# A change to a kernel

A Trainium2 kernel in raw Bass. Each change is traced through the code before it is run; then its result is given, and at the end why.

## The inputs

From the reference program:

~~~python
kernel_name = 'mk_adj_preln_d2_adj_512_629f0f'
~~~

The reference program's inputs, by name, type and shape:

~~~text
x: float32 [128, 128, 512]
adj: float32 [128, 128, 128]
L0_gnn_Wq: float32 [512, 512]
L0_gnn_bq: float32 [512]
L0_gnn_Wk: float32 [512, 512]
L0_gnn_bk: float32 [512]
L0_gnn_Wv: float32 [512, 512]
L0_gnn_bv: float32 [512]
L0_gnn_Wo: float32 [512, 512]
L0_gnn_bo: float32 [512]
L1_gnn_W: float32 [512, 512]
L1_gnn_a: float32 [1024, 1]
~~~

## The kernel

This version passes the check below. Parts that the changes do not touch are left out, as marked.

~~~python
from contextlib import ExitStack
import concourse.bass as bass
from concourse import mybir
ALU = mybir.AluOpType
ACT = mybir.ActivationFunctionType
F32 = mybir.dt.float32
F16 = mybir.dt.float16
BF16 = mybir.dt.bfloat16
I32 = mybir.dt.int32
AX_X = mybir.AxisListType.X
ABSMAX = bass.bass_isa.ReduceOp.max
NORM_BITS = 10
PROD_BITS = 19
PROB_BITS = 14
WEIGHT_TOP = 14
EPS = 1e-5
ALPHA = 0.2
NEG_INF = -9000000000000000.0
MATRICES = "kvqo1"
TURNS = 4
FIRST_SLOT, LOOP_SLOT = -4, 5
def preln_gnn_two_layers(nc, x, adj, Wq, bq, Wk, bk, Wv, bv, Wo, bo, W1, a, out):
    B, S, E = x.shape
    P = 128
    H, D = 8, 64
    C = E // P
    HC = H // C
    assert S == P and E == 512 and H * D == E
    SCORE_SCALE = float(D) ** -0.5 * 2.0
    loops = (B - 6 - LOOP_SLOT) // TURNS
    AFTER = LOOP_SLOT + loops * TURNS
    LAST = B + 4
    ctx = ExitStack()
    with ctx:
        def sb(name, shape, dt=F32):
            return ctx.enter_context(nc.sbuf_tensor(name, shape, dt))
        def bank(name, n=1):
            return ctx.enter_context(nc.psum_tensor(name, [P, n * 512], F32))
        def sem(name):
            return ctx.enter_context(nc.semaphore(name))
        ident = sb("ident", [P, P])
        ident_b = sb("ident_b", [P, P], BF16)
        minus_half = sb("minus_half", [P, 1])
        w_raw = sb("w_raw", [P, 3, C, E])
        wT_hi = {m: sb(f"w{m}T_hi", [P, C, E], F16) for m in MATRICES}
        wT_lo = {m: sb(f"w{m}T_lo", [P, C, E], F16) for m in MATRICES}
        largest = sb("largest", [P, 2, 7])
        power = sb("power", [P, 7])
        scale = sb("scale", [P, 7])
        inverse = sb("inverse", [P, 7])
        bound = sb("bound", [P, 2])
        undo = sb("undo", [P, 6])
        bq_col = sb("bq_col", [P, C])
        bk_col = sb("bk_col", [P, C])
        b_scaled = sb("b_scaled", [P, 2, C])
        bv_row = sb("bv_row", [P, E])
        bo_row = sb("bo_row", [P, E])
        bo_v_col = sb("bo_v_col", [P, C])
        bo_all = sb("bo_all", [P, E])
        a_row = sb("a_row", [P, 2, E])
        scrap = sb("scrap", [P, E])
# ... lines 62 to 64 left out
        barred = sb("barred", [P, TURNS, S], BF16)
        stats = sb("stats", [P, 2, 6])
        mean_var = sb("mean_var", [P, 2, 2])
        var_eps = sb("var_eps", [P, 2])
        rstd = sb("rstd", [P, 2])
        shift = sb("shift", [P, 2])
# ... lines 71 to 90 left out
        x2 = sb("x2", [P, TURNS, E])
        h2 = sb("h2", [P, E])
        h2_parts = sb("h2_parts", [P, 2, 2, E], F16)
        h2T = sb("h2T", [P, 2, 2, C, S], F16)
        wh_hi = sb("wh_hi", [P, 2, E], F16)
        wh_lo = sb("wh_lo", [P, 2, E], F16)
        wh1 = sb("wh1", [P, 1])
        wh2 = sb("wh2", [P, 2])
        edge = sb("edge", [P, S])
        leaky = sb("leaky", [P, S])
        masked_edge = sb("masked_edge", [P, S])
        att = sb("att", [P, S])
        att_stat = sb("att_stat", [P, 4])
        att_hi = sb("att_hi", [P, S], F16)
        att_lo = sb("att_lo", [P, S], F16)
        exp_h = sb("exp_h", [P, E])
        elu_h = sb("elu_h", [P, 2, E])
        y = sb("y", [P, 2, E])
        ps_s = bank("ps_scores", 2)
        ps_qk = (bank("ps_qk_a"), bank("ps_qk_b"))
        ps_v = bank("ps_v_edge")
        ps_wh = bank("ps_whh")
        ps_o = bank("ps_o")
        ps_d = bank("ps_ctx_hout")
        edge_ps = ps_v[:, 0:S]
        barredT_ps = ps_v[:, 256:256 + S // 2].bitcast(BF16)
        w_in = [sem(f"w{m}_in") for m in MATRICES]
        bias_columns_in = sem("bias_columns_in")
        wo_bias_in = sem("wo_bias_in")
        a_in = sem("a_in")
        ident_made = sem("ident_made")
        largest_part = sem("largest_part")
# ... lines 123 to 132 left out
        bo_all_made = sem("bo_all_made")
# ... lines 134 to 175 left out
        stats2 = sem("stats2")
# ... lines 177 to 179 left out
        shift2 = sem("shift2")
# ... lines 181 to 184 left out
        wh_psum = sem("wh_psum")
        wh_hi_made = sem("wh_hi_made")
        wh_lo_made = sem("wh_lo_made")
        wh1_made = sem("wh1_made")
        wh2_made = sem("wh2_made")
        edge_psum = sem("edge_psum")
        edge_made = sem("edge_made")
        leaky_made = sem("leaky_made")
        edge_masked = sem("edge_masked")
        att_max = sem("att_max")
        att_exp = sem("att_exp")
        att_inv = sem("att_inv")
        att_scaled = sem("att_scaled")
        att_hi_made = sem("att_hi_made")
        att_lo_made = sem("att_lo_made")
        hout_psum = sem("hout_psum")
        exp_h_made = sem("exp_h_made")
        exp_h_less_1 = sem("exp_h_less_1")
        elu_made = sem("elu_made")
        y_made = sem("y_made")
        class Counts:
            def __init__(self, engine):
                self.engine, self.turn, self.known = engine, None, {}
            def __call__(self, n, each=TURNS):
                if self.turn is None:
                    return n
                if (n, each) not in self.known:
                    self.known[n, each] = self.engine.snap(self.turn * each + n)
                return self.known[n, each]
            def run(self, slot, before=None):
                for t in range(FIRST_SLOT, LOOP_SLOT):
                    if before:
                        before(t)
                    slot(t)
                with self.engine.Fori(0, loops) as self.turn:
                    self.known = {}
                    for t in range(LOOP_SLOT, LOOP_SLOT + TURNS):
                        slot(t)
                self.turn = None
                for t in range(AFTER, LAST):
                    slot(t)
        def has(u):
            return 0 <= u < B
        TURNED = {-3: (0,), -2: (1, 2), -1: (3,)}
        SPLIT = {-3: (0,), -2: (1, 2), 0: (3,), 1: (4,)}
        W_RING = 5
        def w_psum(k):
            return (ps_o[:], ps_d[:], ps_s[:, :E], ps_s[:, E:], ps_wh[:])[k % W_RING]
        def stacks(t):
            if t % 2 == 0:
                return ((k_hi_hi, 0), (k_hi_hi, D)), ((k_lo_lo, 0), (k_lo_lo, D))
            return ((q_hi_lo, 0),), ((q_hi_lo, D),)
        COPIES = HC * sum(len(part) for t in range(2) for part in stacks(t))
        HALVES = slice(0, H // 2), slice(H // 2, H)
        def pair_ahead(t):
            return (t // 2 + 1) * 2 in range(B)
# ... lines 241 to 244 left out
            def load_w(j):
                if j >= 3:
                    sp.wait_ge(w_lo_part, C * (j - 2))
                w = (Wk, Wv, Wq, Wo, W1)[j]
                sp.dma_start(w_raw[:, j % 3], w.rearrange("(c p) e -> p c e", p=P)).then_inc(w_in[j], 16)
# ... lines 250 to 258 left out
            def before(t):
                if t == -2:
                    for dst, src in ((bv_row, bv), (bo_row, bo)):
                        sp.dma_start(dst[:], src.rearrange("(a d) -> a d", a=1).to_broadcast([P, E]))\
                          .then_inc(wo_bias_in, 16)
                    for half in range(2):
                        sp.dma_start(a_row[:, half],
                                     a[half * E:(half + 1) * E].rearrange("d a -> a d").to_broadcast([P, E]))\
                          .then_inc(a_in, 16)
                if t in (-3, -2):
                    load_w(t + 6)
            def slot(t):
                u = t - 1
                if has(u):
                    sp.wait_ge(p_hi_made, n(2 * (u + 1), 2 * TURNS))
                    sp.wait_ge(p_lo_made, n(2 * (u + 1), 2 * TURNS))
                u = t + 7
                if has(u):
                    at = u if n.turn is None else n.turn * TURNS + u
                    sp.dma_start(x_norm[:, u % TURNS], x[bass.ds(at, 1)].rearrange("a p d -> (a p) d"))\
                      .then_inc(x_norm_in[u % TURNS], 16)
                u = t - 1
                if has(u):
                    sp.dma_start_transpose(pT[:].rearrange("p l h s -> p (l h) s"),
                                           p_parts[:].rearrange("p l h s -> p (l h s)")).then_inc(p_turned, 16)
                u = t - 2
                if has(u):
                    sp.wait_ge(h2_hi_made, n(u + 1))
                    sp.wait_ge(h2_lo_made, n(u + 1))
                u = t + 2
                if has(u):
                    at = u if n.turn is None else n.turn * TURNS + u
                    sp.dma_start(adj_sb[:, u % TURNS], adj[bass.ds(at, 1)].rearrange("a p d -> (a p) d"))\
                      .then_inc(adj_in[u % TURNS], 16)
                u = t - 2
                if has(u):
                    sp.dma_start_transpose(h2T[:, u % 2].rearrange("p h c s -> p (h c) s"),
                                           h2_parts[:, u % 2].rearrange("p h e -> p (h e)"))\
                      .then_inc(h2_turned[u % 2], 16)
                u = t - 4
                if has(u):
                    sp.wait_ge(y_made, n(u + 1))
                    at = u if n.turn is None else n.turn * TURNS + u
                    sp.dma_start(out[bass.ds(at, 1)].rearrange("a p d -> (a p) d"), y[:, u % 2])\
                      .then_inc(y_out[u % 2], 16)
                u = t + 4
                if has(u):
                    sp.wait_ge(h1_hi_made, n(u + 1))
                    sp.wait_ge(h1_lo_made, n(u + 1))
                u = t + 2
                if has(u):
                    at = u if n.turn is None else n.turn * TURNS + u
                    sp.dma_start(x_res[:, u % TURNS], x[bass.ds(at, 1)].rearrange("a p d -> (a p) d"))\
                      .then_inc(x_res_in[u % TURNS], 16)
                u = t + 4
                if has(u):
                    s0 = (u % 2) * S
                    sp.dma_start_transpose(h1T[:, u // 2 % 2, :, :, s0:s0 + S].rearrange("p h c s -> p (h c) s"),
                                           h1_parts[:, u % 2].rearrange("p h e -> p (h e)"))\
                      .then_inc(h1_turned[u % 2], 16)
                if pair_ahead(t):
                    buf = (t // 2 + 1) % 2
                    for part, made, places in zip((qk_hi, qk_lo), (qk_b_hi_made, qk_b_lo_made), stacks(t)):
                        sp.wait_ge(made, n(t + 3))
                        for stack, row in places:
                            for r in range(HC):
                                sp.dma_start(stack[row:row + D, buf, r], part[r * D:(r + 1) * D, t % 2])\
                                  .then_inc(qk_stacked[buf], 16)
# ... lines 327 to 330 left out
        def _(pool):
            n = Counts(pool)
            nc.gpsimd.memset(ident[:], 0.0).then_inc(ident_made, 1)
            nc.gpsimd.memset(minus_half[:], -0.5).then_inc(ident_made, 1)
            pool.wait_ge(ident_made, 2)
            nc.gpsimd.affine_select(out=ident[:], in_=ident[:], compare_op=ALU.not_equal, fill=1.0, base=0,
                                    pattern=[[-1, P]], channel_multiplier=1).then_inc(ident_made, 1)
            pool.wait_ge(ident_made, 3)
            nc.gpsimd.tensor_copy(ident_b[:], ident[:]).then_inc(ident_made, 1)
            def before(t):
                for j in (0,) if t == -4 else (j + 1 for j in SPLIT.get(t, ()) if j < 4):
                    pool.wait_ge(largest_part, j + 1)
                    nc.gpsimd.partition_all_reduce(largest[:, 1, j:j + 1], largest[:, 0, j:j + 1], P, ABSMAX)\
                      .then_inc(largest_all, 1)
                    if j == 0:
                        pool.wait_ge(bias_largest_part, 2)
                        nc.gpsimd.partition_all_reduce(largest[:, 1, 5:7], largest[:, 0, 5:7], P, ABSMAX)\
                          .then_inc(bias_largest_all, 1)
            def low_part(t, f0, hi_made, done):
                pool.wait_ge(hi_made, n(t + 3))
                if t >= 0:
                    pool.wait_ge(qk_stacked[t // 2 % 2], n(16 * COPIES * (t // 2 // 2 + 1), 16 * COPIES))
                nc.gpsimd.tensor_tensor(qk_lo[:, t % 2, f0:f0 + 2], qk[:, f0:f0 + 2], qk_hi[:, t % 2, f0:f0 + 2],
                                        ALU.subtract).then_inc(done, 1)
            def slot(t):
                u = t + 4
                if has(u):
                    pool.wait_ge(var1, n(u + 1))
                    if u >= 1:
                        pool.wait_ge(h1_made, n(u))
                    nc.gpsimd.tensor_tensor(rstd[:, 0:1], var_eps[:, 0:1], minus_half[:], ALU.pow).then_inc(rstd1, 1)
                u = t - 1
                if has(u):
                    if u == 0:
                        pool.wait_ge(bo_all_made, 1)
                    pool.wait_ge(x_res_in[u % TURNS], n(16 * (u // TURNS + 1), 16))
                    nc.gpsimd.tensor_tensor(x_res[:, u % TURNS], x_res[:, u % TURNS], bo_all[:], ALU.add)\
                      .then_inc(x_plus_b, 1)
                if pair_ahead(t):
                    low_part(t, 0, qk_a_hi_made, qk_a_lo_made)
                    low_part(t, 2, qk_b_hi_made, qk_b_lo_made)
                u = t
                if has(u):
                    pool.wait_ge(inv_scaled, n(u + 1))
                    for heads in HALVES:
                        nc.gpsimd.tensor_tensor(probs[:, u % 2, heads], probs[:, u % 2, heads],
                                                row_inv_scaled[:, u % 2, heads].unsqueeze(2)
                                                .to_broadcast([P, H // 2, S]), ALU.mult).then_inc(probs_made, 1)
                    for j, heads in enumerate(HALVES):
                        pool.wait_ge(p_hi_made, n(2 * u + j + 1, 2 * TURNS))
                        nc.gpsimd.tensor_tensor(p_parts[:, 1, heads], probs[:, u % 2, heads], p_parts[:, 0, heads],
                                                ALU.subtract).then_inc(p_lo_made, 1)
                u = t - 1
                if has(u):
                    pool.wait_ge(var2, n(u + 1))
                    if u >= 1:
                        pool.wait_ge(h2_made, n(u))
                    nc.gpsimd.tensor_tensor(rstd[:, 1:2], var_eps[:, 1:2], minus_half[:], ALU.pow).then_inc(rstd2, 1)
                u = t - 3
                if has(u):
                    if u >= 2:
                        pool.wait_ge(y_out[u % 2], n(16 * (u // 2), 32))
                    pool.wait_ge(elu_made, n(u + 1))
                    nc.gpsimd.tensor_tensor(y[:, u % 2], elu_h[:, u % 2], x2[:, u % TURNS], ALU.add)\
                      .then_inc(y_made, 1)
            n.run(slot, before)
        @block.tensor
        def _(pe):
            n = Counts(pe)
            pe.wait_ge(ident_made, 4)
            def before(t):
                for j in TURNED.get(t, ()):
                    pe.wait_ge(w_in[j], 16)
                    for c in range(C):
                        k = C * j + c
                        if k >= W_RING:
                            pe.wait_ge(w_lo_part, k + 1 - W_RING)
                        for f in range(C):
                            mm = pe.transpose(w_psum(k)[:, f * P:(f + 1) * P], w_raw[:, j % 3, f, c * P:(c + 1) * P],
                                              ident[:])
                        mm.then_inc(w_turned, 1)
            def split_product(dst, a_hi, a_lo, b_hi, b_lo, blocks):
                for c in range(blocks):
                    pe.matmul(dst, a_hi(c), b_lo(c), start=(c == 0), stop=False)
                    pe.matmul(dst, a_lo(c), b_hi(c), start=False, stop=False)
                for c in range(blocks):
                    mm = pe.matmul(dst, a_hi(c), b_hi(c), start=False, stop=(c == blocks - 1))
                return mm
            def project_qk(t, dst, f0):
                w, buf = "kq"[t % 2], (t // 2 + 1) % 2
                for f in range(f0, f0 + 2):
                    mm = split_product(dst[:, (f - f0) * 2 * S:(f - f0 + 1) * 2 * S],
                                       lambda c: wT_hi[w][:, c, f * P:(f + 1) * P],
                                       lambda c: wT_lo[w][:, c, f * P:(f + 1) * P],
                                       lambda c: h1T[:, buf, 0, c, :],
                                       lambda c: h1T[:, buf, 1, c, :], C)
                return mm
            def slot(t):
# ... lines 429 to 453 left out
                if has(u):
                    if u == 0:
                        pe.wait_ge(w_lo_part, 2 * C)
                        pe.wait_ge(h1_turned[0], 16)
                    else:
                        pe.wait_ge(v_lo_made, n(u))
                    if has(t - 3):
                        pe.wait_ge(edge_masked, n(t - 2))
                    buf, s0 = u // 2 % 2, (u % 2) * S
                    split_product(ps_v[:], lambda c: h1T[:, buf, 0, c, s0:s0 + S], lambda c: h1T[:, buf, 1, c, s0:s0 + S],
                                  lambda c: wT_hi["v"][:, c], lambda c: wT_lo["v"][:, c], C).then_inc(v_psum, 1)
                u = t - 1
                if has(u):
                    pe.wait_ge(p_turned, n(16 * (u + 1), 64))
                    pe.wait_ge(v_lo_made, n(u + 1))
                    if has(t - 4):
                        pe.wait_ge(elu_made, n(t - 3))
                        pe.wait_ge(exp_h_made, n(t - 3))
                    elif u >= 1:
                        pe.wait_ge(ctx_lo_made, n(u))
                    for h in range(H):
                        f, r, d = h // HC, D * (h % HC), slice(h * D, (h + 1) * D)
                        mm = split_product(ps_d[r:r + D, f * S:(f + 1) * S], lambda c: v_hi[:, u % TURNS, d],
# ... lines 477 to 496 left out
                if has(u):
                    pe.wait_ge(ctx_lo_made, n(u + 1))
                    pe.wait_ge(ctx_hi_made, n(u + 1))
                    if u == 0:
                        pe.wait_ge(w_lo_part, 4 * C)
                        pe.wait_ge(bo_all_made, 1)
                    else:
                        pe.wait_ge(x2_made, n(u))
# ... lines 505 to 507 left out
                if has(u):
                    pe.wait_ge(att_lo_made, n(u + 1))
                    pe.wait_ge(wh_lo_made, n(u + 1))
                    if has(t - 1):
                        pe.wait_ge(ctx_lo_made, n(t))
                        pe.wait_ge(ctx_hi_made, n(t))
                    elif u >= 1:
                        pe.wait_ge(elu_made, n(u))
                    split_product(ps_d[:], lambda c: att_hi[:], lambda c: att_lo[:],
                                  lambda c: wh_hi[:, u % 2], lambda c: wh_lo[:, u % 2], 1).then_inc(hout_psum, 1)
                u = t - 2
                if has(u):
                    pe.wait_ge(wh1_made, n(u + 1))
                    if has(t + 2):
                        pe.wait_ge(v_lo_made, n(t + 3))
                    elif u >= 1:
                        pe.wait_ge(edge_masked, n(u))
                    pe.transpose(edge_ps, wh1[:, 0:1].to_broadcast([P, P]), ident[:])
                    pe.transpose(barredT_ps, barred[:, u % TURNS], ident_b[:]).then_inc(edge_psum, 1)
            n.run(slot, before)
        @block.scalar
        def _(act):
            n = Counts(act)
            def before(t):
                for j in SPLIT.get(t, ()):
                    act.wait_ge(scales_made, j + 1)
                    if j == 4:
                        nc.scalar.activation(wT_hi["1"][:], w_raw[:, j % 3], ACT.Copy, scale=scale[:, j:j + 1])\
                          .then_inc(w_hi_part, 1)
                        continue
                    for c in range(C):
                        k = C * j + c
                        act.wait_ge(w_turned, k + 1)
                        nc.scalar.activation(wT_hi[MATRICES[j]][:, c], w_psum(k), ACT.Copy, scale=scale[:, j:j + 1])\
                          .then_inc(w_hi_part, 1)
            def evacuate_qk(t, src, f0, lo_made, done):
                if t >= -1:
                    act.wait_ge(lo_made, n(t + 2))
                i = t % 2
                for f in range(f0, f0 + 2):
                    ins = nc.scalar.activation(qk[:, f], src[:, (f - f0) * 2 * S:(f - f0 + 1) * 2 * S],
                                               ACT.Identity, bias=b_scaled[:, i, f:f + 1], scale=undo[:, i:i + 1])
                ins.then_inc(done, 1)
            def slot(t):
                u = t - 3
                if has(u):
                    act.wait_ge(att_max, n(u + 1))
                    if u >= 1:
                        act.wait_ge(att_lo_made, n(u))
                    nc.scalar.activation(att[:], masked_edge[:], ACT.Exp, bias=att_stat[:, 0:1],
                                         accum_out=att_stat[:, 1:2]).then_inc(att_exp, 1)
                if pair_ahead(t):
                    act.wait_ge(qk_a_psum, n(t + 3))
                    evacuate_qk(t, ps_qk[0], 0, qk_a_lo_made, qk_a_made)
                u = t + 4
                if has(u):
                    act.wait_ge(shift1, n(u + 1))
                    if u >= 1:
                        act.wait_ge(h1_lo_made, n(u))
                    nc.scalar.activation(h1[:], x_norm[:, u % TURNS], ACT.Relu, bias=shift[:, 0:1],
                                         scale=rstd[:, 0:1]).then_inc(h1_made, 1)
                u = t + 4
                if has(u):
                    act.wait_ge(h1_made, n(u + 1))
                    if u >= 2:
                        act.wait_ge(h1_turned[u % 2], n(16 * (u // 2), 32))
                    nc.scalar.activation(h1_parts[:, u % 2, 0], h1[:], ACT.Copy).then_inc(h1_hi_made, 1)
                if pair_ahead(t):
                    act.wait_ge(qk_b_psum, n(t + 3))
                    evacuate_qk(t, ps_qk[1], 2, qk_b_lo_made, qk_b_made)
                u = t - 1
                if has(u):
                    act.wait_ge(ctx_psum, n(u + 1))
                    nc.scalar.activation(ctxT_hi[:], ps_d[:], ACT.Copy, scale=2.0 ** -PROB_BITS).then_inc(ctx_hi_made, 1)
                u = t
                if has(u):
                    act.wait_ge(max_made, n(u + 1))
                    for h in range(H):
                        ins = nc.scalar.activation(probs[:, u % 2, h], probs[:, u % 2, h], ACT.Exp,
# ... lines 587 to 590 left out
                if has(u):
                    act.wait_ge(v_psum, n(u + 1))
                    nc.scalar.activation(v_hi[:, u % TURNS], ps_v[:], ACT.Copy, scale=2.0 ** -PROD_BITS)\
                      .then_inc(v_hi_made, 1)
                u = t - 2
                if has(u):
                    act.wait_ge(wh_psum, n(u + 1))
                    nc.scalar.activation(wh_hi[:, u % 2], ps_wh[:], ACT.Copy, scale=2.0 ** -PROD_BITS)\
                      .then_inc(wh_hi_made, 1)
                u = t
                if has(u):
                    for j, heads in enumerate(HALVES):
                        act.wait_ge(probs_made, n(2 * u + j + 1, 2 * TURNS))
                        if j == 0 and u >= 1:
                            act.wait_ge(p_turned, n(16 * u, 64))
                        nc.scalar.activation(p_parts[:, 0, heads], probs[:, u % 2, heads], ACT.Copy)\
                          .then_inc(p_hi_made, 1)
                u = t - 3
                if has(u):
                    act.wait_ge(hout_psum, n(u + 1))
                    if u >= 1:
                        act.wait_ge(elu_made, n(u))
                    nc.scalar.activation(exp_h[:], ps_d[:], ACT.Exp, scale=undo[:, 4:5]).then_inc(exp_h_made, 1)
                u = t - 1
                if has(u):
                    act.wait_ge(shift2, n(u + 1))
                    if u >= 1:
                        act.wait_ge(h2_lo_made, n(u))
                    nc.scalar.activation(h2[:], x2[:, u % TURNS], ACT.Relu, bias=shift[:, 1:2],
                                         scale=rstd[:, 1:2]).then_inc(h2_made, 1)
                u = t - 1
                if has(u):
                    act.wait_ge(h2_made, n(u + 1))
                    if u >= 2:
                        act.wait_ge(h2_turned[u % 2], n(16 * (u // 2), 32))
                    nc.scalar.activation(h2_parts[:, u % 2, 0], h2[:], ACT.Copy).then_inc(h2_hi_made, 1)
            n.run(slot, before)
        @block.vector
        def _(dve):
            n = Counts(dve)
            made = [0]
            def step(ins):
                made[0] += 1
                ins.then_inc(step_made, 1)
                dve.wait_ge(step_made, made[0])
            def power_of_two(i, m):
                step(nc.vector.tensor_scalar(power[:, i:i + 1].bitcast(I32), m.bitcast(I32), 23, 23,
                                             ALU.logical_shift_right, ALU.logical_shift_left))
                step(nc.vector.tensor_scalar(inverse[:, i:i + 1], power[:, i:i + 1], 2.0 ** -WEIGHT_TOP, 2.0 ** -112,
                                             ALU.mult, ALU.max))
                return nc.vector.reciprocal(scale[:, i:i + 1], inverse[:, i:i + 1])
            def product(dst, a, b, times):
                step(nc.vector.scalar_tensor_tensor(out=dst, in0=a, scalar=times, in1=b, op0=ALU.mult, op1=ALU.mult))
            def undo_factors(j):
# ... lines 645 to 652 left out
                                                 ALU.mult))
                if j == 2:
                    product(undo[:, 5:6], inverse[:, 5:6], inverse[:, 6:7], SCORE_SCALE)
                if j == 3:
                    product(undo[:, 2:3], inverse[:, 1:2], inverse[:, 3:4], 2.0 ** (PROD_BITS - NORM_BITS))
                if j == 4:
                    step(nc.vector.tensor_scalar(undo[:, 3:4], inverse[:, 4:5], 2.0 ** -NORM_BITS, None, ALU.mult))
                    step(nc.vector.tensor_scalar(undo[:, 4:5], inverse[:, 4:5],
                                                 2.0 ** (PROD_BITS - NORM_BITS - PROB_BITS), None, ALU.mult))
            def magnitude(j):
                dve.wait_ge(w_in[j], 16)
                nc.vector.tensor_reduce(largest[:, 0, j:j + 1], w_raw[:, j % 3].rearrange("p c e -> p (c e)"), AX_X,
                                        ALU.max, apply_absolute_value=True).then_inc(largest_part, 1)
                if j == 0:
                    dve.wait_ge(bias_columns_in, 32)
                    for i, column in enumerate((bk_col, bq_col)):
                        nc.vector.tensor_reduce(largest[:, 0, 5 + i:6 + i], column[:], AX_X, ALU.max,
                                                apply_absolute_value=True).then_inc(bias_largest_part, 1)
            def low_parts(j):
                raw, m = w_raw[:, j % 3], MATRICES[j]
# ... lines 673 to 679 left out
                for k in range(C * j, C * (j + 1)) if j < 4 else (4 * C,):
# ... lines 681 to 683 left out
                    nc.vector.scalar_tensor_tensor(out=dst, in0=src, scalar=scale[:, j:j + 1], in1=hi,
                                                   op0=ALU.mult, op1=ALU.subtract).then_inc(w_lo_part, 1)
            def before(t):
                if t == -4:
                    magnitude(0)
                for j in SPLIT.get(t, ()):
                    dve.wait_ge(largest_all, j + 1)
                    power_of_two(j, largest[:, 1, j:j + 1]).then_inc(scales_made, 1)
                    dve.wait_ge(scales_made, j + 1)
                    undo_factors(j)
                    if j < 4:
                        magnitude(j + 1)
                    low_parts(j)
            def split_low(dst, src, hi, done, scale=None):
                if scale is None:
                    nc.vector.tensor_tensor(dst, src, hi, ALU.subtract).then_inc(done, 1)
                else:
                    nc.vector.scalar_tensor_tensor(out=dst, in0=src, scalar=scale, in1=hi, op0=ALU.mult,
                                                   op1=ALU.subtract).then_inc(done, 1)
            def high_part(t, f0, qk_made, done):
                if t >= 0:
                    dve.wait_ge(qk_stacked[t // 2 % 2], n(16 * COPIES * (t // 2 // 2 + 1), 16 * COPIES))
                dve.wait_ge(qk_made, n(t + 3))
                nc.vector.tensor_copy(qk_hi[:, t % 2, f0:f0 + 2], qk[:, f0:f0 + 2]).then_inc(done, 1)
            def variance(u, i, aggr_s, var_s):
                nc.vector.bn_aggr(mean_var[:, i], stats[:, i]).then_inc(aggr_s, 1)
                dve.wait_ge(aggr_s, n(u + 1))
                nc.vector.tensor_scalar(var_eps[:, i:i + 1], mean_var[:, i, 1:2], EPS, 2.0 ** (-2 * NORM_BITS),
                                        ALU.add, ALU.mult).then_inc(var_s, 1)
            def shifted(u, i, rstd_s, shift_s):
                dve.wait_ge(rstd_s, n(u + 1))
                nc.vector.scalar_tensor_tensor(out=shift[:, i:i + 1], in0=mean_var[:, i, 0:1], scalar=-1.0,
                                               in1=rstd[:, i:i + 1], op0=ALU.mult, op1=ALU.mult).then_inc(shift_s, 1)
            def times_a(u, half):
                if half == 0:
                    if u == 0:
                        dve.wait_ge(a_in, 32)
                    if u >= 1:
                        dve.wait_ge(edge_psum, n(u))
                        dve.wait_ge(wh2_made, n(u))
                else:
                    dve.wait_ge(wh1_made, n(u + 1))
                dst, done = (wh2[:, u % 2:u % 2 + 1], wh2_made) if half else (wh1[:, 0:1], wh1_made)
                nc.vector.tensor_tensor_reduce(out=scrap[:], in0=ps_wh[:], in1=a_row[:, half], scale=undo[:, 3:4],
                                               scalar=0.0, op0=ALU.mult, op1=ALU.add, accum_out=dst).then_inc(done, 1)
            def slot(t):
                u = t - 3
                if has(u):
                    dve.wait_ge(edge_psum, n(u + 1))
                    nc.vector.tensor_scalar(edge[:], edge_ps, wh2[:, u % 2:u % 2 + 1], None, ALU.add)\
                      .then_inc(edge_made, 1)
                    dve.wait_ge(edge_made, n(u + 1))
                    nc.vector.scalar_tensor_tensor(out=leaky[:], in0=edge[:], scalar=ALPHA, in1=edge[:],
                                                   op0=ALU.mult, op1=ALU.max).then_inc(leaky_made, 1)
                    dve.wait_ge(leaky_made, n(u + 1))
                    nc.vector.scalar_tensor_tensor(out=masked_edge[:], in0=barredT_ps, scalar=NEG_INF, in1=leaky[:],
                                                   op0=ALU.mult, op1=ALU.add).then_inc(edge_masked, 1)
                    dve.wait_ge(edge_masked, n(u + 1))
                    nc.vector.tensor_reduce(att_stat[:, 0:1], masked_edge[:], AX_X, ALU.max, negate=True)\
                      .then_inc(att_max, 1)
                u = t + 4
                if has(u):
                    dve.wait_ge(x_norm_in[u % TURNS], n(16 * (u // TURNS + 1), 16))
                    nc.vector.bn_stats(stats[:, 0], x_norm[:, u % TURNS]).then_inc(stats1, 1)
                u = t - 2
# ... lines 749 to 779 left out
                u = t + 4
                if has(u):
                    dve.wait_ge(h1_hi_made, n(u + 1))
                    split_low(h1_parts[:, u % 2, 1], h1[:], h1_parts[:, u % 2, 0], h1_lo_made)
                if t == 1:
                    dve.wait_ge(bo_turned, 1)
                    nc.vector.tensor_tensor(bo_all[:], ps_o[:], bo_row[:], ALU.add).then_inc(bo_all_made, 1)
                if pair_ahead(t):
                    high_part(t, 0, qk_a_made, qk_a_hi_made)
                    high_part(t, 2, qk_b_made, qk_b_hi_made)
                u = t - 1
                if has(u):
                    dve.wait_ge(ctx_hi_made, n(u + 1))
# ... lines 793 to 795 left out
                if has(u):
                    dve.wait_ge(att_exp, n(u + 1))
                    nc.vector.reciprocal(att_stat[:, 2:3], att_stat[:, 1:2]).then_inc(att_inv, 1)
                    dve.wait_ge(att_inv, n(u + 1))
                    nc.vector.tensor_scalar(att_stat[:, 3:4], att_stat[:, 2:3], 2.0 ** PROB_BITS, None, ALU.mult)\
                      .then_inc(att_scaled, 1)
                    dve.wait_ge(att_scaled, n(u + 1))
                    nc.vector.tensor_scalar(att_hi[:], att[:], att_stat[:, 3:4], None, ALU.mult).then_inc(att_hi_made, 1)
                    dve.wait_ge(att_hi_made, n(u + 1))
                    split_low(att_lo[:], att[:], att_hi[:], att_lo_made, att_stat[:, 3:4])
                u = t
                if has(u):
                    dve.wait_ge(exp_made, n(u + 1))
                    nc.vector.reciprocal(row_inv[:, u % 2], row_sum[:, u % 2]).then_inc(inv_made, 1)
                    dve.wait_ge(inv_made, n(u + 1))
                    nc.vector.tensor_scalar(row_inv_scaled[:, u % 2], row_inv[:, u % 2], 2.0 ** PROB_BITS, None,
                                            ALU.mult).then_inc(inv_scaled, 1)
                u = t + 2
                if has(u):
# ... lines 815 to 818 left out
                    times_a(t - 2, 0)
                u = t - 1
                if has(u):
                    dve.wait_ge(x_plus_b, n(u + 1))
                    dve.wait_ge(o_psum, n(u + 1))
                    if u >= TURNS:
                        dve.wait_ge(y_made, n(u - TURNS + 1))
                    nc.vector.scalar_tensor_tensor(out=x2[:, u % TURNS], in0=ps_o[:], scalar=undo[:, 2:3],
                                                   in1=x_res[:, u % TURNS], op0=ALU.mult, op1=ALU.add)\
                      .then_inc(x2_made, 1)
                if has(t - 2):
                    times_a(t - 2, 1)
                u = t - 1
                if has(u):
                    dve.wait_ge(x2_made, n(u + 1))
                    nc.vector.bn_stats(stats[:, 1], x2[:, u % TURNS]).then_inc(stats2, 1)
                u = t - 2
                if has(u):
                    split_low(wh_lo[:, u % 2], ps_wh[:], wh_hi[:, u % 2], wh_lo_made, 2.0 ** -PROD_BITS)
                u = t - 1
                if has(u):
                    dve.wait_ge(stats2, n(u + 1))
                    if u >= 1:
                        dve.wait_ge(shift2, n(u))
                u = t - 3
                if has(u):
                    dve.wait_ge(exp_h_made, n(u + 1))
                    nc.vector.tensor_scalar(exp_h[:], exp_h[:], 1.0, -1.0, ALU.min, ALU.add).then_inc(exp_h_less_1, 1)
                u = t - 1
                if has(u):
                    variance(u, 1, aggr2, var2)
                u = t - 3
                if has(u):
                    dve.wait_ge(exp_h_less_1, n(u + 1))
                    if u >= 2:
                        dve.wait_ge(y_made, n(u - 1))
                    nc.vector.scalar_tensor_tensor(out=elu_h[:, u % 2], in0=ps_d[:], scalar=undo[:, 4:5], in1=exp_h[:],
                                                   op0=ALU.mult, op1=ALU.max).then_inc(elu_made, 1)
                u = t - 1
                if has(u):
                    if u >= 1:
                        dve.wait_ge(h2_made, n(u))
                    shifted(u, 1, rstd2, shift2)
            n.run(slot, before)
_INS = ["x", "adj", "L0_gnn_Wq", "L0_gnn_bq", "L0_gnn_Wk", "L0_gnn_bk", "L0_gnn_Wv", "L0_gnn_bv", "L0_gnn_Wo",
        "L0_gnn_bo", "L1_gnn_W", "L1_gnn_a"]
def kernel(**inputs):
# ... lines 866 to 871 left out
    for name in _INS:
        array = _np.ascontiguousarray(inputs[name])
        arrays[f"in_{name}"] = array
        args.append(nc.dram_tensor(f"in_{name}", array.shape, _mybir.dt.from_np(array.dtype), kind="ExternalInput").ap())
    args.append(nc.dram_tensor("out", inputs["x"].shape, _mybir.dt.float32, kind="ExternalOutput").ap())
# ... lines 877 to 880 left out
~~~

## The check

Each version is built for the chip and then run in the instruction-level simulator with its race detector on. The run must end, and the outputs must be finite and agree with the reference within bounds. A version can fail by a data race, a semaphore race, a deadlock, NaN or inf, wrong values, a read of memory that it has not written, or a refusal by the build. The simulator fills memory that was never written with NaN and refuses most reads of bytes that still belong to an earlier tile.

## Change 1, to the kernel above

~~~diff
--- before.py
+++ after.py
@@ -16,6 +16,7 @@
 EPS = 1e-5
 ALPHA = 0.2
 NEG_INF = -9000000000000000.0
+BAR = NEG_INF / ALPHA
 MATRICES = "kvqo1"
 TURNS = 4
 FIRST_SLOT, LOOP_SLOT = -4, 5
@@ -39,7 +40,6 @@
         def sem(name):
             return ctx.enter_context(nc.semaphore(name))
         ident = sb("ident", [P, P])
-        ident_b = sb("ident_b", [P, P], BF16)
         minus_half = sb("minus_half", [P, 1])
         w_raw = sb("w_raw", [P, 3, C, E])
         wT_hi = {m: sb(f"w{m}T_hi", [P, C, E], F16) for m in MATRICES}
@@ -49,7 +49,7 @@
         scale = sb("scale", [P, 7])
         inverse = sb("inverse", [P, 7])
         bound = sb("bound", [P, 2])
-        undo = sb("undo", [P, 6])
+        undo = sb("undo", [P, 7])
         bq_col = sb("bq_col", [P, C])
         bk_col = sb("bk_col", [P, C])
         b_scaled = sb("b_scaled", [P, 2, C])
@@ -96,15 +96,16 @@
         wh_lo = sb("wh_lo", [P, 2, E], F16)
         wh1 = sb("wh1", [P, 1])
         wh2 = sb("wh2", [P, 2])
-        edge = sb("edge", [P, S])
+        bar = sb("bar", [P, P], BF16)
+        edge_relu = sb("edge_relu", [P, S])
         leaky = sb("leaky", [P, S])
-        masked_edge = sb("masked_edge", [P, S])
         att = sb("att", [P, S])
+        att_norm = sb("att_norm", [P, S])
         att_stat = sb("att_stat", [P, 4])
         att_hi = sb("att_hi", [P, S], F16)
         att_lo = sb("att_lo", [P, S], F16)
         exp_h = sb("exp_h", [P, E])
-        elu_h = sb("elu_h", [P, 2, E])
+        relu_h = sb("relu_h", [P, E])
         y = sb("y", [P, 2, E])
         ps_s = bank("ps_scores", 2)
         ps_qk = (bank("ps_qk_a"), bank("ps_qk_b"))
@@ -113,7 +114,6 @@
         ps_o = bank("ps_o")
         ps_d = bank("ps_ctx_hout")
         edge_ps = ps_v[:, 0:S]
-        barredT_ps = ps_v[:, 256:256 + S // 2].bitcast(BF16)
         w_in = [sem(f"w{m}_in") for m in MATRICES]
         bias_columns_in = sem("bias_columns_in")
         wo_bias_in = sem("wo_bias_in")
@@ -188,19 +188,19 @@
         wh1_made = sem("wh1_made")
         wh2_made = sem("wh2_made")
         edge_psum = sem("edge_psum")
-        edge_made = sem("edge_made")
+        edge_relu_made = sem("edge_relu_made")
         leaky_made = sem("leaky_made")
-        edge_masked = sem("edge_masked")
         att_max = sem("att_max")
         att_exp = sem("att_exp")
         att_inv = sem("att_inv")
         att_scaled = sem("att_scaled")
+        att_norm_made = sem("att_norm_made")
         att_hi_made = sem("att_hi_made")
         att_lo_made = sem("att_lo_made")
         hout_psum = sem("hout_psum")
         exp_h_made = sem("exp_h_made")
-        exp_h_less_1 = sem("exp_h_less_1")
-        elu_made = sem("elu_made")
+        relu_h_made = sem("relu_h_made")
+        elu_x_made = sem("elu_x_made")
         y_made = sem("y_made")
         class Counts:
             def __init__(self, engine):
@@ -336,7 +336,7 @@
             nc.gpsimd.affine_select(out=ident[:], in_=ident[:], compare_op=ALU.not_equal, fill=1.0, base=0,
                                     pattern=[[-1, P]], channel_multiplier=1).then_inc(ident_made, 1)
             pool.wait_ge(ident_made, 3)
-            nc.gpsimd.tensor_copy(ident_b[:], ident[:]).then_inc(ident_made, 1)
+            nc.gpsimd.tensor_scalar(bar[:], ident[:], BAR, None, ALU.mult).then_inc(ident_made, 1)
             def before(t):
                 for j in (0,) if t == -4 else (j + 1 for j in SPLIT.get(t, ()) if j < 4):
                     pool.wait_ge(largest_part, j + 1)
@@ -369,6 +369,10 @@
                 if pair_ahead(t):
                     low_part(t, 0, qk_a_hi_made, qk_a_lo_made)
                     low_part(t, 2, qk_b_hi_made, qk_b_lo_made)
+                u = t - 3
+                if has(u):
+                    pool.wait_ge(att_hi_made, n(u + 1))
+                    nc.gpsimd.tensor_tensor(att_lo[:], att_norm[:], att_hi[:], ALU.subtract).then_inc(att_lo_made, 1)
                 u = t
                 if has(u):
                     pool.wait_ge(inv_scaled, n(u + 1))
@@ -390,9 +394,9 @@
                 if has(u):
                     if u >= 2:
                         pool.wait_ge(y_out[u % 2], n(16 * (u // 2), 32))
-                    pool.wait_ge(elu_made, n(u + 1))
-                    nc.gpsimd.tensor_tensor(y[:, u % 2], elu_h[:, u % 2], x2[:, u % TURNS], ALU.add)\
-                      .then_inc(y_made, 1)
+                    pool.wait_ge(elu_x_made, n(u + 1))
+                    pool.wait_ge(relu_h_made, n(u + 1))
+                    nc.gpsimd.tensor_tensor(y[:, u % 2], exp_h[:], relu_h[:], ALU.add).then_inc(y_made, 1)
             n.run(slot, before)
         @block.tensor
         def _(pe):
@@ -458,7 +462,7 @@
                     else:
                         pe.wait_ge(v_lo_made, n(u))
                     if has(t - 3):
-                        pe.wait_ge(edge_masked, n(t - 2))
+                        pe.wait_ge(leaky_made, n(t - 2))
                     buf, s0 = u // 2 % 2, (u % 2) * S
                     split_product(ps_v[:], lambda c: h1T[:, buf, 0, c, s0:s0 + S], lambda c: h1T[:, buf, 1, c, s0:s0 + S],
                                   lambda c: wT_hi["v"][:, c], lambda c: wT_lo["v"][:, c], C).then_inc(v_psum, 1)
@@ -467,7 +471,7 @@
                     pe.wait_ge(p_turned, n(16 * (u + 1), 64))
                     pe.wait_ge(v_lo_made, n(u + 1))
                     if has(t - 4):
-                        pe.wait_ge(elu_made, n(t - 3))
+                        pe.wait_ge(relu_h_made, n(t - 3))
                         pe.wait_ge(exp_h_made, n(t - 3))
                     elif u >= 1:
                         pe.wait_ge(ctx_lo_made, n(u))
@@ -512,7 +516,7 @@
                         pe.wait_ge(ctx_lo_made, n(t))
                         pe.wait_ge(ctx_hi_made, n(t))
                     elif u >= 1:
-                        pe.wait_ge(elu_made, n(u))
+                        pe.wait_ge(relu_h_made, n(u))
                     split_product(ps_d[:], lambda c: att_hi[:], lambda c: att_lo[:],
                                   lambda c: wh_hi[:, u % 2], lambda c: wh_lo[:, u % 2], 1).then_inc(hout_psum, 1)
                 u = t - 2
@@ -521,9 +525,10 @@
                     if has(t + 2):
                         pe.wait_ge(v_lo_made, n(t + 3))
                     elif u >= 1:
-                        pe.wait_ge(edge_masked, n(u))
-                    pe.transpose(edge_ps, wh1[:, 0:1].to_broadcast([P, P]), ident[:])
-                    pe.transpose(barredT_ps, barred[:, u % TURNS], ident_b[:]).then_inc(edge_psum, 1)
+                        pe.wait_ge(leaky_made, n(u))
+                    pe.matmul(edge_ps, wh1[:, 0:1].to_broadcast([P, P]), ident[:], is_transpose=True,
+                              start=True, stop=False)
+                    pe.matmul(edge_ps, barred[:, u % TURNS], bar[:], start=False, stop=True).then_inc(edge_psum, 1)
             n.run(slot, before)
         @block.scalar
         def _(act):
@@ -551,10 +556,18 @@
             def slot(t):
                 u = t - 3
                 if has(u):
+                    act.wait_ge(edge_psum, n(u + 1))
+                    act.wait_ge(wh2_made, n(u + 1))
+                    if u >= 1:
+                        act.wait_ge(leaky_made, n(u))
+                    nc.scalar.activation(edge_relu[:], edge_ps, ACT.Relu, bias=wh2[:, u % 2:u % 2 + 1],
+                                         scale=1.0 - ALPHA).then_inc(edge_relu_made, 1)
+                u = t - 3
+                if has(u):
                     act.wait_ge(att_max, n(u + 1))
                     if u >= 1:
-                        act.wait_ge(att_lo_made, n(u))
-                    nc.scalar.activation(att[:], masked_edge[:], ACT.Exp, bias=att_stat[:, 0:1],
+                        act.wait_ge(att_norm_made, n(u))
+                    nc.scalar.activation(att[:], leaky[:], ACT.Exp, bias=att_stat[:, 0:1],
                                          accum_out=att_stat[:, 1:2]).then_inc(att_exp, 1)
                 if pair_ahead(t):
                     act.wait_ge(qk_a_psum, n(t + 3))
@@ -609,8 +622,9 @@
                 if has(u):
                     act.wait_ge(hout_psum, n(u + 1))
                     if u >= 1:
-                        act.wait_ge(elu_made, n(u))
+                        act.wait_ge(y_made, n(u))
                     nc.scalar.activation(exp_h[:], ps_d[:], ACT.Exp, scale=undo[:, 4:5]).then_inc(exp_h_made, 1)
+                    nc.scalar.activation(relu_h[:], ps_d[:], ACT.Relu, scale=undo[:, 4:5]).then_inc(relu_h_made, 1)
                 u = t - 1
                 if has(u):
                     act.wait_ge(shift2, n(u + 1))
@@ -656,6 +670,8 @@
                 if j == 3:
                     product(undo[:, 2:3], inverse[:, 1:2], inverse[:, 3:4], 2.0 ** (PROD_BITS - NORM_BITS))
                 if j == 4:
+                    step(nc.vector.tensor_scalar(undo[:, 6:7], inverse[:, 4:5], 2.0 ** -NORM_BITS, 1.0 - ALPHA,
+                                                 ALU.mult, ALU.mult))
                     step(nc.vector.tensor_scalar(undo[:, 3:4], inverse[:, 4:5], 2.0 ** -NORM_BITS, None, ALU.mult))
                     step(nc.vector.tensor_scalar(undo[:, 4:5], inverse[:, 4:5],
                                                  2.0 ** (PROD_BITS - NORM_BITS - PROB_BITS), None, ALU.mult))
@@ -712,8 +728,8 @@
                                         ALU.add, ALU.mult).then_inc(var_s, 1)
             def shifted(u, i, rstd_s, shift_s):
                 dve.wait_ge(rstd_s, n(u + 1))
-                nc.vector.scalar_tensor_tensor(out=shift[:, i:i + 1], in0=mean_var[:, i, 0:1], scalar=-1.0,
-                                               in1=rstd[:, i:i + 1], op0=ALU.mult, op1=ALU.mult).then_inc(shift_s, 1)
+                nc.vector.tensor_scalar(shift[:, i:i + 1], mean_var[:, i, 0:1], rstd[:, i:i + 1], -1.0,
+                                        ALU.mult, ALU.mult).then_inc(shift_s, 1)
             def times_a(u, half):
                 if half == 0:
                     if u == 0:
@@ -724,22 +740,17 @@
                 else:
                     dve.wait_ge(wh1_made, n(u + 1))
                 dst, done = (wh2[:, u % 2:u % 2 + 1], wh2_made) if half else (wh1[:, 0:1], wh1_made)
-                nc.vector.tensor_tensor_reduce(out=scrap[:], in0=ps_wh[:], in1=a_row[:, half], scale=undo[:, 3:4],
+                nc.vector.tensor_tensor_reduce(out=scrap[:], in0=ps_wh[:], in1=a_row[:, half],
+                                               scale=(undo[:, 3:4], undo[:, 6:7])[half],
                                                scalar=0.0, op0=ALU.mult, op1=ALU.add, accum_out=dst).then_inc(done, 1)
             def slot(t):
                 u = t - 3
                 if has(u):
-                    dve.wait_ge(edge_psum, n(u + 1))
-                    nc.vector.tensor_scalar(edge[:], edge_ps, wh2[:, u % 2:u % 2 + 1], None, ALU.add)\
-                      .then_inc(edge_made, 1)
-                    dve.wait_ge(edge_made, n(u + 1))
-                    nc.vector.scalar_tensor_tensor(out=leaky[:], in0=edge[:], scalar=ALPHA, in1=edge[:],
-                                                   op0=ALU.mult, op1=ALU.max).then_inc(leaky_made, 1)
+                    dve.wait_ge(edge_relu_made, n(u + 1))
+                    nc.vector.scalar_tensor_tensor(out=leaky[:], in0=edge_ps, scalar=ALPHA, in1=edge_relu[:],
+                                                   op0=ALU.mult, op1=ALU.add).then_inc(leaky_made, 1)
                     dve.wait_ge(leaky_made, n(u + 1))
-                    nc.vector.scalar_tensor_tensor(out=masked_edge[:], in0=barredT_ps, scalar=NEG_INF, in1=leaky[:],
-                                                   op0=ALU.mult, op1=ALU.add).then_inc(edge_masked, 1)
-                    dve.wait_ge(edge_masked, n(u + 1))
-                    nc.vector.tensor_reduce(att_stat[:, 0:1], masked_edge[:], AX_X, ALU.max, negate=True)\
+                    nc.vector.tensor_reduce(att_stat[:, 0:1], leaky[:], AX_X, ALU.max, negate=True)\
                       .then_inc(att_max, 1)
                 u = t + 4
                 if has(u):
@@ -783,7 +794,8 @@
                     split_low(h1_parts[:, u % 2, 1], h1[:], h1_parts[:, u % 2, 0], h1_lo_made)
                 if t == 1:
                     dve.wait_ge(bo_turned, 1)
-                    nc.vector.tensor_tensor(bo_all[:], ps_o[:], bo_row[:], ALU.add).then_inc(bo_all_made, 1)
+                    nc.vector.scalar_tensor_tensor(out=bo_all[:], in0=ps_o[:], scalar=-1.0, in1=bo_row[:],
+                                                   op0=ALU.add, op1=ALU.add).then_inc(bo_all_made, 1)
                 if pair_ahead(t):
                     high_part(t, 0, qk_a_made, qk_a_hi_made)
                     high_part(t, 2, qk_b_made, qk_b_hi_made)
@@ -800,9 +812,13 @@
                     nc.vector.tensor_scalar(att_stat[:, 3:4], att_stat[:, 2:3], 2.0 ** PROB_BITS, None, ALU.mult)\
                       .then_inc(att_scaled, 1)
                     dve.wait_ge(att_scaled, n(u + 1))
-                    nc.vector.tensor_scalar(att_hi[:], att[:], att_stat[:, 3:4], None, ALU.mult).then_inc(att_hi_made, 1)
-                    dve.wait_ge(att_hi_made, n(u + 1))
-                    split_low(att_lo[:], att[:], att_hi[:], att_lo_made, att_stat[:, 3:4])
+                    if u >= 1:
+                        dve.wait_ge(att_lo_made, n(u))
+                        dve.wait_ge(hout_psum, n(u))
+                    nc.vector.tensor_scalar(att_norm[:], att[:], att_stat[:, 3:4], None, ALU.mult)\
+                      .then_inc(att_norm_made, 1)
+                    dve.wait_ge(att_norm_made, n(u + 1))
+                    nc.vector.tensor_copy(att_hi[:], att_norm[:]).then_inc(att_hi_made, 1)
                 u = t
                 if has(u):
                     dve.wait_ge(exp_made, n(u + 1))
@@ -822,7 +838,7 @@
                     dve.wait_ge(x_plus_b, n(u + 1))
                     dve.wait_ge(o_psum, n(u + 1))
                     if u >= TURNS:
-                        dve.wait_ge(y_made, n(u - TURNS + 1))
+                        dve.wait_ge(elu_x_made, n(u - TURNS + 1))
                     nc.vector.scalar_tensor_tensor(out=x2[:, u % TURNS], in0=ps_o[:], scalar=undo[:, 2:3],
                                                    in1=x_res[:, u % TURNS], op0=ALU.mult, op1=ALU.add)\
                       .then_inc(x2_made, 1)
@@ -832,28 +848,22 @@
                 if has(u):
                     dve.wait_ge(x2_made, n(u + 1))
                     nc.vector.bn_stats(stats[:, 1], x2[:, u % TURNS]).then_inc(stats2, 1)
+                u = t - 1
+                if has(u):
+                    dve.wait_ge(stats2, n(u + 1))
+                    if u >= 1:
+                        dve.wait_ge(shift2, n(u))
                 u = t - 2
                 if has(u):
                     split_low(wh_lo[:, u % 2], ps_wh[:], wh_hi[:, u % 2], wh_lo_made, 2.0 ** -PROD_BITS)
-                u = t - 1
-                if has(u):
-                    dve.wait_ge(stats2, n(u + 1))
-                    if u >= 1:
-                        dve.wait_ge(shift2, n(u))
-                u = t - 3
-                if has(u):
-                    dve.wait_ge(exp_h_made, n(u + 1))
-                    nc.vector.tensor_scalar(exp_h[:], exp_h[:], 1.0, -1.0, ALU.min, ALU.add).then_inc(exp_h_less_1, 1)
                 u = t - 1
                 if has(u):
                     variance(u, 1, aggr2, var2)
                 u = t - 3
                 if has(u):
-                    dve.wait_ge(exp_h_less_1, n(u + 1))
-                    if u >= 2:
-                        dve.wait_ge(y_made, n(u - 1))
-                    nc.vector.scalar_tensor_tensor(out=elu_h[:, u % 2], in0=ps_d[:], scalar=undo[:, 4:5], in1=exp_h[:],
-                                                   op0=ALU.mult, op1=ALU.max).then_inc(elu_made, 1)
+                    dve.wait_ge(exp_h_made, n(u + 1))
+                    nc.vector.scalar_tensor_tensor(out=exp_h[:], in0=exp_h[:], scalar=1.0, in1=x2[:, u % TURNS],
+                                                   op0=ALU.min, op1=ALU.add).then_inc(elu_x_made, 1)
                 u = t - 1
                 if has(u):
                     if u >= 1:
~~~

### Trace

1. Hunks in order.
 - `BAR` is added. `ident_b` becomes `bar` (bf16), and `undo` gains column 6.
 - `edge`, `masked_edge` and `elu_h` go; `edge_relu`, `att_norm` and `relu_h` come. `barredT_ps` goes.
 - Four semaphores are removed and four added: `edge_relu_made`, `att_norm_made`, `relu_h_made`, `elu_x_made`.
 - Pool: builds `bar`, makes `att_lo`, and y = `exp_h` + `relu_h`.
 - PE: waits are renamed; an fp32 transpose and a bf16 matmul share `edge_ps`.
 - ACT: `edge_relu` and `relu_h` are added; the waits before `att` and `exp_h` change.
 - DVE: `undo[:, 6:7]`, `shifted`, `times_a` scale, `leaky`, `bo_all` minus 1, `att_norm`, the x2 wait, a moved `stats2` block, in-place `exp_h`.

2. Space and names. Per partition, 256+512+512+4096 bytes leave, and 256+512+512+2048+4 arrive, so usage shrinks. `ident_made` still reaches 4. No printed line uses a removed name; some bodies are left out (kernel, low_parts, slot, undo_factors) and are not guessed at.

3. Edge algebra. `wh1` uses `undo[:, 3:4]`; `wh2` uses column 6, which is column 3 times 0.8. An unbarred entry gives relu(0.8·wh1[j] + 0.8·wh2[i]) + 0.2·wh1[j], which is leaky(wh1[j]+wh2[i]) − 0.2·wh2[i]. The missing term is constant along row i, and the row softmax removes it. A barred entry has about −4.5e16 in PSUM: the relu gives 0 and 0.2 of it gives about −9e15. bf16 rounding of `BAR` is harmless there, and the value is finite.

4. Does the second matmul add or overwrite? The first is `is_transpose=True, start=True, stop=False` into fp32 `edge_ps`; the second has `start=False`. The Trainium skill's PSUM page says an fp32 transpose sets the written bits, and that the exception is transposes to narrower outputs. So the matmul accumulates onto the transposed `wh1`. `barred.T @ bar` puts barred[j,i]·BAR at [i,j], the orientation the removed transpose gave. Zeros in `bar` are −0, so unbarred entries keep `wh1` exactly. Each matmul has matching operand dtypes (fp32/fp32, bf16/bf16). Whether the builder has a view on the mixed group, the Trainium skill does not say.

5. The `ps_v` bank. Could ACT and DVE read it together, or PE overwrite it? ACT waits `edge_psum` n(u+1) and reads; DVE waits `edge_relu_made` n(u+1) before `leaky`; PE's V product waits `leaky_made` n(t-2). At t=3, u=0: edge_psum 1, edge_relu 1, leaky 1, and PE's wait is for 1. At t=6 the wait is for 4, matching u=3. In the tail, with no V product, the transpose waits `leaky_made` n(u). One chain orders PE, ACT, DVE, PE.

6. `wh2`, `edge_relu`, `leaky`. ACT waits `wh2_made` before the bias read. `wh2[u%2]` is rewritten at slot u+2, after DVE's `edge_relu_made` wait for u−1 in that slot, so the u−2 read is over. `edge_relu` is rewritten after `leaky_made` n(u). `leaky` u is written after DVE's previous-slot `att_exp` n(u), so the exp of u−1 has read it; that exp waited `att_max`, so the reduce had too.

7. `att` chain. ACT overwrites `att` after `att_norm_made` n(u), its only remaining reader. DVE writes `att_norm` after `att_lo_made` n(u), so the Pool subtract of u−1 is finished, and after `hout_psum` n(u), so PE has read the old `att_hi` and `att_lo`. Pool writes `att_lo` after `att_hi_made` n(u+1), which inherits the `hout_psum` wait. PE's `att_lo_made` wait therefore covers both halves. For u=0 no prior reader exists.

8. Does the Pool block deadlock? In slot t Pool waits `att_hi` before `probs`. DVE reaches `att` after `high_part` and the ctx step, which in this slot need Pool only for `rstd1`, earlier in the slot. ctx t−1 needs `p_turned` from SP's transpose, which waits `p_lo_made` from Pool's slot t−1. DVE's `inv_scaled`, which Pool needs next, follows the att block and itself needs only ACT's exp. The added DVE `hout_psum` n(u) wait refers to PE's slot t−1, which precedes the ctx product DVE already waited on. ACT's new first wait, `edge_psum`, is from PE's slot t−1. No cycle appears in the printed lines.

9. ELU algebra. `bo_all` carries −1 into x2. Layer 2 normalises x2, so mean and variance handling cancel the shift, and h2 is unchanged. y = min(exp,1) + (x2 true − 1) + relu(h), equal to elu(h) + x2 true: min(exp,1) − 1 is the negative branch and 0 for positive h. `bo_all` has no other printed consumer than Pool's `x_res` add.

10. `exp_h` and `relu_h` hazards. ACT writes both after `y_made` n(u), so y of u−1 has read both; DVE's in-place update of u−1 is earlier still. DVE waits `exp_h_made`; Pool waits `elu_x_made` and `relu_h_made`.
 - `ps_d`: ctx waits both `relu_h_made` n(t-3) and `exp_h_made` n(t-3).
 - The tail hout waits only `relu_h_made` n(u). Is the exp's read of `ps_d` covered? DVE's slot t−1 update waited `exp_h_made` for u−1, then DVE made `att_hi` u, then Pool made `att_lo`, which PE waits for. It is covered.
 - ACT waiting on `y_made` for u−1 concerns Pool's previous slot, whose inputs are also from that slot, so no circle forms.

11. x2 reuse. At u=4 DVE waits `elu_x_made` 1, the last added reader of slot 0, on its own engine. ACT's h2 read was already awaited through `h2_made` in earlier slots. Pool no longer reads x2. The wait suits the new reader.

12. Small items. `shifted` uses a `[P, 1]` pointer with an immediate −1.0, both fp32, and is numerically the same product. `undo[:, 6:7]` goes through `step`, before any `times_a`. The `stats2`/`shift2` block moves up past wh_lo; it holds only DVE's own earlier work. `leaky` and `bo_all` each have one PSUM input. Pool's new operands are all SBUF. Relu is in every activation set.

13. Weighing. Orderings, counts and algebra all close in the printed lines. The riskiest new access is the accumulation onto a transpose in `edge_ps`; the `start=True` fp32 transpose followed by `start=False` closes it. The next riskiest is the tail `ps_d` reuse, closed through `att_lo_made`. The forecast is a pass, with residual doubt about how the builder treats the mixed transpose group.

Verdict before the run: it passes the check (chance of passing: 85 in 100).

### Result

The version passed the check. It also gave the right result on a Trainium2 chip.

## Why change 1 passed

A near version was refused by the build:

~~~text
AssertionError: ran out of SBUF while allocating tensor y (dt.float32[128, 2, 512]); need 4096B, have 2752B (base=226592, top=229344)
  line 891, in kernel: preln_gnn_two_layers(nc, *args)
  line 110, in preln_gnn_two_layers: y = sb("y", [P, 2, E])
  line 37, in sb: return ctx.enter_context(nc.sbuf_tensor(name, shape, dt))
~~~

From that version to this one:

~~~diff
--- before.py
+++ after.py
@@ -107,5 +107,4 @@
         exp_h = sb("exp_h", [P, E])
         relu_h = sb("relu_h", [P, E])
-        elu_x = sb("elu_x", [P, 2, E])
         y = sb("y", [P, 2, E])
         ps_s = bank("ps_scores", 2)
@@ -398,5 +397,5 @@
                     pool.wait_ge(elu_x_made, n(u + 1))
                     pool.wait_ge(relu_h_made, n(u + 1))
-                    nc.gpsimd.tensor_tensor(y[:, u % 2], elu_x[:, u % 2], relu_h[:], ALU.add).then_inc(y_made, 1)
+                    nc.gpsimd.tensor_tensor(y[:, u % 2], exp_h[:], relu_h[:], ALU.add).then_inc(y_made, 1)
             n.run(slot, before)
         @block.tensor
@@ -624,5 +623,4 @@
                     act.wait_ge(hout_psum, n(u + 1))
                     if u >= 1:
-                        act.wait_ge(elu_x_made, n(u))
                         act.wait_ge(y_made, n(u))
                     nc.scalar.activation(exp_h[:], ps_d[:], ACT.Exp, scale=undo[:, 4:5]).then_inc(exp_h_made, 1)
@@ -851,12 +849,12 @@
                     dve.wait_ge(x2_made, n(u + 1))
                     nc.vector.bn_stats(stats[:, 1], x2[:, u % TURNS]).then_inc(stats2, 1)
+                u = t - 1
+                if has(u):
+                    dve.wait_ge(stats2, n(u + 1))
+                    if u >= 1:
+                        dve.wait_ge(shift2, n(u))
                 u = t - 2
                 if has(u):
                     split_low(wh_lo[:, u % 2], ps_wh[:], wh_hi[:, u % 2], wh_lo_made, 2.0 ** -PROD_BITS)
-                u = t - 1
-                if has(u):
-                    dve.wait_ge(stats2, n(u + 1))
-                    if u >= 1:
-                        dve.wait_ge(shift2, n(u))
                 u = t - 1
                 if has(u):
@@ -865,7 +863,5 @@
                 if has(u):
                     dve.wait_ge(exp_h_made, n(u + 1))
-                    if u >= 2:
-                        dve.wait_ge(y_made, n(u - 1))
-                    nc.vector.scalar_tensor_tensor(out=elu_x[:, u % 2], in0=exp_h[:], scalar=1.0, in1=x2[:, u % TURNS],
+                    nc.vector.scalar_tensor_tensor(out=exp_h[:], in0=exp_h[:], scalar=1.0, in1=x2[:, u % TURNS],
                                                    op0=ALU.min, op1=ALU.add).then_inc(elu_x_made, 1)
                 u = t - 1
~~~

The tightest place is SBUF space, together with the in-place reuse that buys it. The change drops 256+512+512+4096 = 5376 bytes per partition and adds 4+256+512+512+2048 = 3332, a net 2044 less. The near version also allocated `elu_x = sb("elu_x", [P, 2, E])`, 4096 bytes, and the build stopped at `y`: "need 4096B, have 2752B", 1344 short. Without `elu_x`, by the same count, `y` finds 6848 and leaves 2752. The deciding rule, that a tensor must fit in what remains, comes from the message; the SBUF page's 224 KiB (229376 bytes) lies just above its `top=229344`.

The price is that `exp_h` is written by ACT, rewritten by DVE with `out=exp_h[:], in0=exp_h[:]`, and read by Pool. DVE waits `exp_h_made`, Pool waits `elu_x_made`, and ACT waits `y_made, n(u)` before the next Exp, so one buffer suffices. The last wait covers `relu_h` too. The near version's dropped DVE wait, `y_made, n(u - 1)`, guarded the reuse of `elu_x[:, u % 2]`, whichever half that is, and has nothing left to guard. The moved `stats2` block plays no part in the message. A version lacking ACT's `y_made` wait was not run.

The trace in hindsight. The forecast was right. Step 2 decided the space question: its sums, 5376 out and 3332 in, recount correctly and make usage shrink. Step 10 closed the in-place `exp_h` through `y_made`, `exp_h_made` and `elu_x_made`. The pass settles the doubt in steps 4 and 13: the builder accepted the fp32 transpose with `start=True` followed by the bf16 matmul, and the chip's right result supports the accumulation. Step 8 rested partly on left-out slot lines, as did step 9's "no other printed consumer"; the run found no deadlock and right values.

To carry over. When a change to a kernel near the SBUF limit swaps buffers, sum the bytes removed and added; where a separate output is folded into its input, check that the first writer waits for the last reader, here ACT's `y_made` wait before rewriting `exp_h`.
